# Splitting the expert weights into high and low parts: the high part now comes from casting DMAs on the GpSimd queue instead of ScalarE copies

A Trainium2 kernel in raw Bass, reviewed for correctness before it was run.

## The reference

~~~python
import numpy as np
import jax
import jax.numpy as jnp
def _softmax(x, axis=-1):
    return jax.nn.softmax(x, axis=axis)
def _gelu(x):
    return jax.nn.gelu(x, approximate=True)
def _silu(x):
    return jax.nn.silu(x)
def _sigmoid(x):
    return jax.nn.sigmoid(x)
def _layernorm(x, axis=-1, eps=1e-05):
    m = jnp.mean(x, axis=axis, keepdims=True)
    v = jnp.var(x, axis=axis, keepdims=True)
    return (x - m) / jnp.sqrt(v + eps)
def _scatter_add(tgt, idx, src, axis=0):
    return tgt.at[idx].add(src)
def _segment_sum(src, seg, n):
    return jax.ops.segment_sum(src, seg, n)
kernel_name = 'mk_adj_ffn_d1_adj_r2_c44228'
def setup_inputs(seed: int=0):
    np.random.seed(seed)
    _w = jnp.asarray
    def _rec_inputs():
        import jax
        import jax.numpy as jnp
        _gk = jax.random.key(seed)
        x = -0.0001546 + 1 * jax.random.normal(jax.random.fold_in(_gk, 1), (128, 128, 128), jnp.float32)
        _a = jax.random.bernoulli(jax.random.fold_in(_gk, 2), 0.125, (128, 128))
        _a = jnp.logical_or(_a, jnp.swapaxes(_a, -1, -2))
        _a = jnp.logical_or(_a, jnp.eye(128, dtype=bool))
        _af = _a.astype(jnp.float32)
        _af = _af * jax.random.uniform(jax.random.fold_in(_gk, 3), (128, 128), jnp.float32, 0.05, 0.999927)
        adj = _af
        return (x, adj)
    x, adj = _rec_inputs()
    def _L0_gnn_setup():
        import jax, jax.numpy as jnp
        import numpy as np
        B, N, D = (2048, 128, 128)
        key = jax.random.key(seed)
        ks = jax.random.split(key, 6)
        return {'label': jax.random.normal(ks[0], (B, N, D), dtype=jnp.float32), 'adj_in': jax.random.uniform(ks[1], (N, N), dtype=jnp.float32), 'adj_out': jax.random.uniform(ks[2], (N, N), dtype=jnp.float32), 'edge_bias': jnp.zeros((N, D), dtype=jnp.float32), 'gate_weight': jax.random.normal(ks[3], (D, 1), dtype=jnp.float32) * (6.0 / (D + 1)) ** 0.5, 'bias_gate': jnp.zeros((N, 1), dtype=jnp.float32), 'out_edge_bias': jnp.zeros((N, D), dtype=jnp.float32), 'out_gate_weight': jax.random.normal(ks[4], (D, 1), dtype=jnp.float32) * (6.0 / (D + 1)) ** 0.5, 'out_bias_gate': jnp.zeros((N, 1), dtype=jnp.float32), 'loop_gate': jax.random.normal(ks[5], (D, 1), dtype=jnp.float32) * (6.0 / (D + 1)) ** 0.5}
    _L0_gnn_all = _L0_gnn_setup()
    _L0_gnn_in = {k: v for k, v in _L0_gnn_all.items() if k in ('edge_bias', 'gate_weight', 'bias_gate', 'out_edge_bias', 'out_gate_weight', 'out_bias_gate', 'loop_gate')}
    del _L0_gnn_all
    def _L0_ffn_setup():
        import jax, jax.numpy as jnp
        import numpy as np
        TOP_K = 2
        key = jax.random.key(seed)
        ks = jax.random.split(key, 4)
        B, L, D, H, E = (8, 2048, 128, 512, 8)
        s = 0.02
        return {'x': jax.random.normal(ks[0], (B, L, D), jnp.float32), 'Wg': jax.random.normal(ks[1], (D, E), jnp.float32) * s, 'bg': jnp.zeros((E,), jnp.float32), 'W1': jax.random.normal(ks[2], (E, D, H), jnp.float32) * s, 'b1': jnp.zeros((E, H), jnp.float32), 'W2': jax.random.normal(ks[3], (E, H, D), jnp.float32) * s, 'b2': jnp.zeros((E, D), jnp.float32)}
    _L0_ffn_all = _L0_ffn_setup()
    _L0_ffn_in = {k: v for k, v in _L0_ffn_all.items() if k in ('Wg', 'bg', 'W1', 'b1', 'W2', 'b2')}
    del _L0_ffn_all
    return {'x': x, 'adj': adj, 'L0_gnn_edge_bias': _L0_gnn_in['edge_bias'], 'L0_gnn_gate_weight': _L0_gnn_in['gate_weight'], 'L0_gnn_bias_gate': _L0_gnn_in['bias_gate'], 'L0_gnn_out_edge_bias': _L0_gnn_in['out_edge_bias'], 'L0_gnn_out_gate_weight': _L0_gnn_in['out_gate_weight'], 'L0_gnn_out_bias_gate': _L0_gnn_in['out_bias_gate'], 'L0_gnn_loop_gate': _L0_gnn_in['loop_gate'], 'L0_ffn_Wg': _L0_ffn_in['Wg'], 'L0_ffn_bg': _L0_ffn_in['bg'], 'L0_ffn_W1': _L0_ffn_in['W1'], 'L0_ffn_b1': _L0_ffn_in['b1'], 'L0_ffn_W2': _L0_ffn_in['W2'], 'L0_ffn_b2': _L0_ffn_in['b2']}
def reference(x, adj, L0_gnn_edge_bias, L0_gnn_gate_weight, L0_gnn_bias_gate, L0_gnn_out_edge_bias, L0_gnn_out_gate_weight, L0_gnn_out_bias_gate, L0_gnn_loop_gate, L0_ffn_Wg, L0_ffn_bg, L0_ffn_W1, L0_ffn_b1, L0_ffn_W2, L0_ffn_b2):
    import jax
    import jax.numpy as jnp
    def _L0_gnn_ref(label, adj_in, adj_out, edge_bias, gate_weight, bias_gate, out_edge_bias, out_gate_weight, out_bias_gate, loop_gate):
        import jax, jax.numpy as jnp
        import numpy as np
        B, N, D = (2048, 128, 128)
        h = label
        origin = jax.lax.stop_gradient(jnp.where(adj_in <= 0, adj_in, 1.0))
        h_in = jnp.einsum('mn,bnd->bmd', origin * adj_in, h)
        in_gate = jnp.einsum('bnd,do->bno', h, gate_weight) + bias_gate
        msg_in = (h_in + edge_bias) * jax.nn.sigmoid(in_gate)
        h_out = jnp.einsum('mn,bnd->bmd', origin.T * adj_out, h)
        out_gate = jnp.einsum('bnd,do->bno', h, out_gate_weight) + out_bias_gate
        msg_out = (h_out + out_edge_bias) * jax.nn.sigmoid(out_gate)
        lp_gate = jnp.einsum('bnd,do->bno', h, loop_gate)
        msg_loop = h * jax.nn.sigmoid(lp_gate)
        return jax.nn.relu(msg_in + msg_out + msg_loop)
    def _L0_ffn_ref(x, Wg, bg, W1, b1, W2, b2):
        import jax, jax.numpy as jnp
        import numpy as np
        TOP_K = 2
        B, L, D = x.shape
        E = W1.shape[0]
        xf = x.reshape(-1, D)
        gate_logits = xf @ Wg + bg
        top_w, top_i = jax.lax.top_k(gate_logits, TOP_K)
        top_w = jax.nn.softmax(top_w, axis=-1)
        w_dense = jnp.sum(jax.nn.one_hot(top_i, E, dtype=xf.dtype) * top_w[..., None], axis=1)
        out = jnp.zeros_like(xf)
        for e in range(E):
            h = jax.nn.gelu(xf @ W1[e] + b1[e], approximate=False)
            out = out + w_dense[:, e:e + 1] * (h @ W2[e] + b2[e])
        return out.reshape(B, L, D)
    x = x + _L0_gnn_ref(_layernorm(x, axis=-1), adj, adj, L0_gnn_edge_bias, L0_gnn_gate_weight, L0_gnn_bias_gate, L0_gnn_out_edge_bias, L0_gnn_out_gate_weight, L0_gnn_out_bias_gate, L0_gnn_loop_gate)
    x = x + _L0_ffn_ref(_layernorm(x, axis=-1), L0_ffn_Wg, L0_ffn_bg, L0_ffn_W1, L0_ffn_b1, L0_ffn_W2, L0_ffn_b2)
    return x
_drawn_inputs = setup_inputs
def setup_inputs(seed=0):
    import zlib
    import numpy as np
    out = dict(_drawn_inputs(seed))
    spreads = {'L0_gnn_edge_bias': (0.0, 0.555),
     'L0_gnn_bias_gate': (0.0, 0.628),
     'L0_gnn_out_edge_bias': (0.0, 0.557),
     'L0_gnn_out_bias_gate': (0.0, 0.628),
     'L0_ffn_bg': (0.0, 0.554),
     'L0_ffn_b1': (0.0, 0.8),
     'L0_ffn_b2': (0.0, 0.351)}
    factors = {'L0_ffn_W1': 4.59, 'L0_ffn_W2': 4.187}
    for name, (base, spread) in spreads.items():
        noise = np.random.default_rng([zlib.crc32(name.encode()), seed]).standard_normal(out[name].shape)
        drawn = base * np.exp(spread * noise) if base else spread * noise
        out[name] = jnp.asarray(drawn.astype(out[name].dtype))
    for name, factor in factors.items():
        out[name] = (out[name] * factor).astype(out[name].dtype)
    return out
~~~

## The kernel before

This version passed the check below.

Parts that the change does not touch are left out, as marked.

~~~python
from contextlib import ExitStack
import concourse.bass as bass
from concourse import mybir
F32 = mybir.dt.float32
F32R = mybir.dt.float32r
BF16 = mybir.dt.bfloat16
I32 = mybir.dt.int32
U32 = mybir.dt.uint32
ALU = mybir.AluOpType
ACT = mybir.ActivationFunctionType
AX_X = mybir.AxisListType.X
P = 128
G = 8
E = 8
EPS = 1e-5
RSQRT_SEED = float(0x5F3759DF)
TILE = 256
BLK = TILE // P
ROW = 2 * P + 4
W_AT, NEXT_AT, TOKEN_AT = 2 * P, 2 * P + 2, 2 * P + 3
PASSES = 2
NREG = PASSES * E
BIG = float(1 << 23)
class Turn:
# ... lines 25 to 35 left out
    def real(self):
        return not isinstance(self.index, int) or 0 <= self.index < self.total
def wait_turn(eng, sem, each, turn, more):
    value = turn.group * (each * turn.unroll) + (each * turn.step + more)
    if not isinstance(value, int) or value > 0:
        eng.wait_ge(sem, value)
def wait_slot(eng, sems, each, turn, more):
# ... lines 43 to 56 left out
def program(nc, x, x_turned, adj, edges, gate_weights, gate_biases, Wg, bg, W1, W2, biases, out):
    N, NB, D = x.shape
    H = W1.shape[2]
    assert N == P and D == P and NB % (4 * G) == 0 and W1.shape[1] == E
    FC = H // P
    CHUNKS = NB // G
    TOKENS = NB * N
    NU = TOKENS // TILE + E - 2
    UNITS = PASSES * NU
    HIGH = (E - 2) * TOKENS
    NROWS = 2 * (E - 1) * TOKENS + TILE
    UA, UT = 4, 16
    WR, BR, GR, AHEAD = 2, 8, 16, 4
    EARLY = [2 * AHEAD, 3 * AHEAD]
    IN, BACK = 3, 4
    LATE = 1
    PART = CHUNKS - 4
    RING = 5
    assert CHUNKS % UA == 0 and E == 8 and NU <= P and 16 * NROWS < 1 << 24
    LAG = 6
    TURNS = CHUNKS + LAG
    CUT = NU // UT
    LOAD_SPANS = [(1, CUT), (CUT + 1, UNITS // UT)]
    def unit_at(k):
        return Turn(k // UT, k % UT, UT, UNITS)
    ALL = 48 * (UNITS // 48 + 1)
# ... lines 83 to 90 left out
    w_dram = nc.dram_tensor("w_split", (E, 2, P, 2 * H), F32).ap()
    rows = nc.dram_tensor("rows", (NROWS, ROW), F32).ap()
    out_rows = out.rearrange("b n d -> (b n) d")
    with ExitStack() as ctx:
        def sb(name, shape, dt=F32):
            return ctx.enter_context(nc.sbuf_tensor(name, list(shape), dt))
        def sem(name):
            return ctx.enter_context(nc.semaphore(name))
        bank = ctx.enter_context(nc.psum_tensor("bank", [P, 8, 512], F32))
# ... lines 100 to 179 left out
        b_t = sb("b_t", [P, BR, FC + 1])
        assert GR * BLK == 4 * G and (PART - 1) % RING == 1 and GR == 4 * AHEAD
        got = row[:, 1:5].rearrange("p r (s j) k -> p (r s) j k", j=BLK)
        got_i = got.bitcast(I32)
# ... lines 184 to 186 left out
        act_f = sb("act_f", [P, 2, FC, TILE])
        act_hi = sb("act_hi", [P, LATE + 1, FC, TILE], F32R)
        act_lo = sb("act_lo", [P, LATE + 1, FC, TILE], F32R)
        y_t = sb("y_t", [P, BACK, TILE])
        assert FC * TILE == 2 * H and WR == 2 and G * ROW >= 4 * H
        w_raw = []
        for held in (row[:, 3], row[:, 4]):
            w_raw += [held.rearrange("p g k -> p (g k)")[:, 2 * H * k:2 * H * (k + 1)] for k in range(2)]
        w_raw += [act_f[:, k].rearrange("p c m -> p (c m)") for k in range(2)]
        w_raw = [held.rearrange("p (e h) -> p e h", e=2) for held in w_raw] + [w_in[:, k] for k in range(2)]
        w_hi = [w_up[:, k] for k in range(E // 2)] + [held[:, k] for held in (w1_t, w2_t) for k in range(WR)]
        zero = ends_rep[:].rearrange("p i k t -> p (i k t)")[:, 0:ROW]
        ps_t = bank[:, 0:2, :].rearrange("p k (g m) -> p k g m", g=4)
        ps_in = bank[:, 2:4, :].rearrange("p k (g m) -> p k g m", g=4)
        ps_out = bank[:, 4:6, :].rearrange("p k (g m) -> p k g m", g=4)
        ps_gate = bank[:, 6, 0:4 * G].rearrange("p (g k) -> p g k", k=4)
        ps_mean = bank[:, 6, 0:3]
        ps_logit = bank[:, 7, 64:64 + G * E].rearrange("p (g e) -> p g e", e=E)
        ps_rank = bank[:, 6, 64:64 + NREG * G].rearrange("p (c g) -> p c g", g=G)
        ps_tot = bank[:, 7, 0:NREG].rearrange("p (k e) -> p k e", e=E)
        ps_part = bank[:, 7, NREG:2 * NREG].rearrange("p (k e) -> p k e", e=E)
        ps_table = bank[0:32, 5, 0:P]
        ps_ends = bank[:, 4, :].rearrange("p (i k t) -> p i k t", i=2, k=PASSES)
        def ps_h(t, half):
            return bank[:, (2 * t.index + half) % 3, :].rearrange("p (c m) -> p c m", m=TILE)
        def ps_y(t):
            return bank[:, 3 + t.slot(2), 0:TILE]
        def ps_o(t):
            return bank[:, bank_of_outputs(t.index), 0:TILE].rearrange("p (j m) -> p j m", j=BLK)
        def ps_x(t):
            return bank[:, bank_of_rows(t.index), 0:TILE]
        s_const = sem("pool_constants")
        s_iota = sem("iota_copies")
        s_small = sem("small_inputs_loaded")
        s_adjin = sem("adj_loaded")
        s_blank = sem("first_rows_of_regions_cleared")
        s_adjt = sem("adj_transposed")
        s_adjc = sem("adj_transposed_copied")
        s_adj = sem("adj_matrices_ready")
        s_x = [sem(f"x_loaded{i}") for i in range(4)]
        s_norms = sem("norms_ready")
        s_h = sem("h_ready")
        s_xt_in = [sem(f"turned_x_loaded{i}") for i in range(2)]
        s_mean = sem("means_of_gate_weights_in_psum")
        s_centred = sem("gate_weights_centred")
        s_gate = sem("gates_in_psum")
        s_gnorm = sem("gates_scaled")
        s_pin = sem("inner_products_in_psum")
        s_prod = sem("products_in_psum")
        s_oread = sem("outer_products_read")
        s_sig = sem("sigmoids_ready")
        s_tin = sem("t_in_ready")
        s_tout = sem("t_out_added")
        s_loop = sem("loop_terms_ready")
        s_x1 = sem("x1_ready")
        s_h2 = sem("h2_ready")
        s_h2t_ps = sem("h2T_in_psum")
        s_h2t = sem("h2T_copied")
        s_logit = sem("logits_in_psum")
        s_lsum = sem("logits_read")
        s_margin = sem("margins_ready")
        s_rw = sem("row_weights_ready")
        s_hot = sem("counts_of_chunk_ready")
        s_rank = sem("ranks_in_psum")
        s_rread = sem("ranks_read")
        s_slot = sem("rows_placed")
        s_row = [sem(f"row_scattered{i}") for i in range(4)]
        s_late = [sem(f"late_row_scattered{i}") for i in range(CHUNKS - PART)]
        s_land = sem("late_chunks_landed")
        s_dve = sem("dve_own")
        s_pool = sem("pool_own")
        s_tot = sem("totals_in_psum")
        s_ends = sem("ends_of_units_ready")
        s_ends_ps = sem("ends_on_all_partitions")
        s_part = sem("part_of_counts_ready")
        s_code = sem("unit_codes_ready")
        s_tab_ps = sem("unit_codes_transposed")
        s_tab = sem("unit_table_ready")
        s_pre = sem("first_weights_loaded")
        s_wl = [sem(f"w_staged{i}") for i in range(E)]
        s_whi = sem("w_hi_ready")
        s_wlo = sem("w_lo_ready")
        s_ws = sem("w_split_stored")
        s_wlo_out = sem("w_lo_of_row_slots_stored")
        s_w1 = [sem(f"first_layer_of_slot{i}") for i in range(WR)]
        s_w2 = [sem(f"second_layer_of_slot{i}") for i in range(WR)]
        s_bt = [sem(f"biases_of_slot{i}") for i in range(BR)]
        s_got = [sem(f"unit_rows_loaded{i}") for i in range(GR)]
        s_xt = sem("unit_transposed")
        s_inhi = sem("unit_hi")
        s_inlo = sem("unit_lo")
        s_mm1 = sem("hidden_in_psum")
        s_act = sem("gelu_done")
        s_hhi = sem("hidden_hi")
        s_hlo = sem("hidden_lo")
        s_mm2 = sem("expert_out_in_psum")
        s_y = sem("expert_out_copied")
        s_o = sem("outputs_transposed")
        s_done = sem("unit_summed")
        s_out = [sem(f"unit_rows_scattered{i}") for i in range(GR)]
        s_landed = sem("first_pass_units_landed")
        N_CONST = 19
        block = ctx.enter_context(nc.Block())
        @block.sync
        def _(sp):
            def load_x(t):
                if t.real:
                    wait_turn(sp, s_x1, 1, t.back(4), 1)
                    b = t.index * G
                    sp.dma_start(xs[:, t.slot(4)], x[:, bass.ds(b, G), :]).then_inc(s_x[t.slot(4)], 16)
                    wait_turn(sp, s_gate, 1, t, -1)
                    sp.dma_start(x_t[:, t.slot(2)], x_turned[:, bass.ds(b, G), :]).then_inc(s_xt_in[t.slot(2)], 16)
            def load_w(k):
                layer, e = k // (E // 2), 2 * (k % (E // 2))
                sp.dma_start(w_raw[k], (W1, W2)[layer][:, e:e + 2, :]).then_inc(s_wl[k], 16)
            def split_at(k):
                layer, e = k // (E // 2), 2 * (k % (E // 2))
                return w_dram[e:e + 2, layer].rearrange("e p h -> p e h")
            def store_hi(k):
                sp.wait_ge(s_whi, k + 1)
                sp.dma_start(split_at(k)[:, :, 0:H], w_hi[k].bitcast(F32)).then_inc(s_ws, 16)
            def store_lo(k):
                sp.wait_ge(s_wlo, k + 1)
                sp.dma_start(split_at(k)[:, :, H:2 * H], w_raw[k]).then_inc(s_wlo_out if k < 4 else s_ws, 16)
            def chunk_of(k):
                return Turn(k // UA, k % UA, UA, CHUNKS)
            def clear(first, until):
                for c in range(first, until):
                    sp.dma_start(rows[c * TOKENS:c * TOKENS + TILE].rearrange("(p j) k -> p j k", j=BLK),
                                 zero.unsqueeze(1).to_broadcast([P, BLK, ROW])).then_inc(s_blank, 16)
            load_x(chunk_of(0))
            sp.dma_start(adj_s[:], adj).then_inc(s_adjin, 16)
            load_x(chunk_of(1))
            for k in range(2):
                load_w(k)
            load_x(chunk_of(2))
            for k in range(2, 4):
                load_w(k)
            load_x(chunk_of(3))
            for k in range(4, E):
                load_w(k)
            load_x(chunk_of(4))
            for k in range(4):
                store_lo(k)
            load_x(chunk_of(5))
            clear(0, 7)
            load_x(chunk_of(6))
            clear(7, 2 * (E - 1))
            load_x(chunk_of(7))
            for k in range(4):
                store_hi(k)
            load_x(chunk_of(8))
            for k in range(4, E):
                store_lo(k)
            load_x(chunk_of(9))
            for k in range(4, E):
                store_hi(k)
            for k in range(10, CHUNKS):
                load_x(chunk_of(k))
            sp.wait_ge(s_ws, 16 * (2 * E - 4))
            sp.wait_ge(s_wlo_out, 16 * 4)
            for k in range(WR):
                for layer, dst in enumerate((w1_t, w2_t)):
                    sp.dma_start(dst[:, k].bitcast(F32).rearrange("p k h -> p (k h)"), w_dram[0, layer]).then_inc(s_pre, 16)
            sp.wait_ge(s_blank, 16 * 2 * (E - 1))
            sp.wait_ge(s_pre, 16 * 2 * WR)
            sp.wait_ge(s_tab, 1)
            MOST = 16 * (NROWS - 2 * TILE) + 2 * E - 1
            def entries(column, first, n, most, least=0):
                _, values = nc.values_load_multi_w_load_instructions(
                    table[column:column + 1, bass.ds(first, n)], engines=[mybir.EngineType.SP], min_val=least, max_val=most,
                    skip_runtime_bounds_check_because="VectorE makes the table's entries from counts that lie in these bounds")
                return values
            def codes(first, n):
                k = int(not isinstance(first, int) or first >= NU)
                return entries(k, first - k * NU, n, MOST)
            def rows_in(t, both):
                if t.real:
                    at = sp.snap(both >> 4, min_val=0, max_val=NROWS - TILE)
                    g = t.slot(GR)
                    wait_slot(sp, s_out, 16 * BLK, t, 0)
                    sp.dma_start(got[:, g].rearrange("p j k -> p (j k)"),
                                 rows[bass.ds(at, TILE)].rearrange("(p j) k -> p (j k)", j=BLK)).then_inc(s_got[g], 16)
            def layer_in(t, code_, layer):
                if t.real:
                    held, new = sp.snap(code_ & 8, min_val=0, max_val=8), sp.snap(code_ & 7, min_val=0, max_val=E - 1)
                    k = t.slot(WR)
                    dst, sems = ((w1_t, s_w1), (w2_t, s_w2))[layer]
                    sp.to_reg(new)
                    with sp.If_ne(sp.to_reg(held), 8):
                        if layer == 0:
                            wait_turn(sp, s_mm1, 2, t, 2 - 2 * WR)
                        else:
                            wait_turn(sp, s_mm2, 1, t, 1 - WR)
                        sp.dma_start(dst[:, k].bitcast(F32).rearrange("p k h -> p (k h)"),
                                     w_dram[bass.ds(new, 1), layer].rearrange("a p h -> (a p) h")).then_inc(sems[k], 16)
                    with sp.Else():
                        wait_slot(sp, sems, 16, t, 0)
                        sp.sem_inc(sems[k], 16)
            def biases_in(t, code_):
# ... lines 387 to 415 left out
                    if k + AHEAD < EARLY[0]:
                        ready(k + AHEAD)
                    elif k + AHEAD == EARLY[0]:
                        sp.wait_ge(s_land, CHUNKS - PART + 1)
                    rows_in(unit_at(k + AHEAD), now[k])
            def second_pass(until):
                early = entries(PASSES + 1, 0, AHEAD, MOST)
                needs = entries(2 * PASSES, 0, EARLY[1], NU + 1, 1)
                for k in range(AHEAD):
                    sp.wait_ge(s_landed, needs[k] & 127)
                    rows_in(unit_at(NU + k), early[k])
                now = codes(NU, until - NU + 1)
                layer_in(unit_at(NU), now[0], 0)
                biases_in(unit_at(NU), now[0])
                for k in range(until - NU):
                    step(unit_at(NU + k), now[k], now[k + 1], rows_too=False)
                    if k + AHEAD < EARLY[1]:
                        sp.wait_ge(s_landed, needs[k + AHEAD] & 127)
                    else:
                        sp.wait_ge(s_landed, NU + 1)
                    rows_in(unit_at(NU + k + AHEAD), now[k])
            def group(g, k):
                now = entries(k, g * UT - k * NU, UT + 1, MOST)
                for i in range(UT):
                    step(Turn(g, i, UT, UNITS), now[i], now[i + 1])
            def written_out(first, until):
                n = min(until + 1, (first // NU + 1) * NU) - first
                now = codes(first, n)
                for k in range(first, until):
                    i = k - first
                    step(unit_at(k), now[i], now[i + 1] if i + 1 < n else None, rows_too=k + AHEAD < NU or k >= NU)
            first_pass(LOAD_SPANS[0][0] * UT)
            with sp.Fori(*LOAD_SPANS[0]) as g:
                group(g, 0)
            written_out(LOAD_SPANS[0][1] * UT, NU)
            second_pass(LOAD_SPANS[1][0] * UT)
            with sp.Fori(*LOAD_SPANS[1]) as g:
                group(g, 1)
            written_out(LOAD_SPANS[1][1] * UT, UNITS)
            for i in range(GR):
                sp.wait_ge(s_out[i], 16 * BLK * ((UNITS + GR - 1 - i) // GR))
        @block.gpsimd
        def _(pool):
            own = Own(pool, s_pool)
            pool.memset(ident[:], 0.0).then_inc(s_const, 1)
            pool.memset(ones_b[:], 1.0).then_inc(s_const, 1)
            pool.memset(keep[:], 1.0).then_inc(s_const, 1)
            pool.memset(mean_m[:], 1.0 / D).then_inc(s_const, 1)
            pool.memset(zero, 0.0).then_inc(s_const, 1)
            pool.memset(keep_c[:], 1.0).then_inc(s_const, 1)
            pool.memset(region[:], 0.0).then_inc(s_const, 1)
            pool.memset(code[:], 0.0).then_inc(s_const, 1)
            pool.iota(iota_i[:], pattern=[[1, E]], base=0, channel_multiplier=0).then_inc(s_const, 1)
            pool.iota(node_i[:], pattern=[[0, 1]], base=0, channel_multiplier=1).then_inc(s_const, 1)
            pool.iota(token_of[:], pattern=[[N, NB]], base=0, channel_multiplier=1).then_inc(s_const, 1)
            pool.iota(slot_i[:], pattern=[[1, BLK]], base=0, channel_multiplier=BLK).then_inc(s_const, 1)
            for k in range(PASSES):
                pool.memset(start_f[:, k:k + 1], float(k * HIGH - TOKENS) + 7 / 16).then_inc(s_const, 1)
            pool.wait_ge(s_const, 14)
            pool.affine_select(out=ident[:], in_=ident[:], pattern=[[-1, P]], compare_op=ALU.not_equal,
                               fill=1.0, base=0, channel_multiplier=1).then_inc(s_const, 1)
            pool.affine_select(out=before[:], in_=ones_b[:], pattern=[[1, P]], compare_op=ALU.is_gt,
                               fill=0.0, base=0, channel_multiplier=-1).then_inc(s_const, 1)
            pool.memset(keep[:, :, 0:1], 0.0).then_inc(s_const, 1)
            pool.memset(keep_c[:, :, 0:1], 0.0).then_inc(s_const, 1)
            for e in range(1, E):
                own(pool.memset(region[0:1, e, :], float(e * TOKENS)))
                own(pool.memset(region[0:1, E + e, :], float(HIGH + e * TOKENS)))
            own.sync()
            pool.memset(iota_i[:, 0:1], 0).then_inc(s_const, 1)
            def scatter_rows(t):
                if t.real:
                    wait_turn(pool, s_slot, 1, t, 1)
                    wait_turn(pool, s_rw, 1, t, 1)
                    r = t.index % RING
                    landing = s_row[t.index % 4] if t.index < PART else s_late[t.index - PART]
                    for b in range(G):
                        pool.indirect_dma_start(out=rows, out_offset=bass.IndirectOffsetOnAxis(ap=slot_low[:, r, b:b + 1], axis=0),
                                                in_=row[:, r, b, :], in_offset=None, bounds_check=NROWS - 1,
                                                oob_is_err=False).then_inc(landing, 16)
            def split_lo(k):
                pool.wait_ge(s_whi, k + 1)
                for e in range(2):
                    last = pool.tensor_tensor(w_raw[k][:, e].bitcast(F32R), w_raw[k][:, e], w_hi[k][:, e].bitcast(F32), ALU.subtract)
                last.then_inc(s_wlo, 1)
            for k in range(E):
                split_lo(k)
            pool.sem_inc(s_landed, 1)
            pool.sem_inc(s_land, 1)
            pool.wait_ge(s_blank, 16 * 2 * (E - 1))
            for k in range(CHUNKS + 1):
                scatter_rows(Turn(k // UA, k % UA, UA, CHUNKS))
                if k > PART:
                    pool.wait_ge(s_late[k - 1 - PART], 16 * G)
                    pool.sem_inc(s_land, 1)
            def landed(t):
                wait_slot(pool, s_out, 16 * BLK, t, 16 * BLK)
                pool.sem_inc(s_landed, 1)
            def scatter(t):
                second = t.index >= NU
                if not second and t.back(3).real:
                    landed(t.back(3))
                if t.index == NU:
                    for k in (3, 2, 1):
                        landed(t.back(k))
                wait_turn(pool, s_done, 1, t, 1)
                g = t.slot(GR)
                for j in range(BLK):
                    at = bass.IndirectOffsetOnAxis(ap=to_row[:, g, j:j + 1], axis=0)
                    if second:
                        pool.indirect_dma_start(out=out_rows, out_offset=at, in_=got[:, g, j, P:2 * P], in_offset=None,
                                                bounds_check=TOKENS - 1, oob_is_err=False).then_inc(s_out[g], 16)
                    else:
                        pool.indirect_dma_start(out=rows, out_offset=at, in_=got[:, g, j, :], in_offset=None,
                                                bounds_check=NROWS - 1, oob_is_err=False).then_inc(s_out[g], 16)
            for k in range(UNITS):
                scatter(unit(k))
        @block.scalar
        def _(act):
            act.dma_start(gate_w[:], gate_weights).then_inc(s_small, 16)
            act.dma_start(eb[:], edges).then_inc(s_small, 16)
            act.dma_start(gate_b[:], gate_biases).then_inc(s_small, 16)
            act.dma_start(wg_s[:], Wg).then_inc(s_small, 16)
            act.dma_start(bg_s[:], bg.partition_broadcast(P)).then_inc(s_small, 16)
            def split_hi(k):
                act.wait_ge(s_wl[k], 16)
                for e in range(2):
                    last = act.activation(w_hi[k][:, e], w_raw[k][:, e], ACT.Copy)
                last.then_inc(s_whi, 1)
            def gates(t):
                if t.real:
                    if isinstance(t.index, int) and t.index == 0:
                        act.wait_ge(s_small, 16 * 5)
                    wait_turn(act, s_gnorm, 1, t, 1)
                    wait_turn(act, s_tout, 2, t, -2)
                    for k in range(3):
                        bias = gate_b[:, k:k + 1] if k < 2 else 0.0
                        last = act.activation(sig[:, t.slot(2), k, :], gate[:, k, :], ACT.Sigmoid, bias=bias)
                    last.then_inc(s_sig, 1)
            def times_in(t, halves):
                if t.real:
                    wait_turn(act, s_sig, 1, t, 1)
                    for k in halves:
                        wait_turn(act, s_pin, 2, t, k + 1)
                        wait_turn(act, s_oread, 2, t, k - 1)
                        for b in range(4 * k, 4 * k + 4):
                            last = act.activation(t_in[:, b, :], ps_in[:, k, b % 4, :], ACT.Copy, scale=sig[:, t.slot(2), 0, b:b + 1])
                        last.then_inc(s_tin, 1)
            def loop_terms(t, k):
                if t.real:
                    wait_turn(act, s_tout, 2, t, k - 1)
                    for b in range(4 * k, 4 * k + 4):
                        last = act.activation(t_loop[:, b, :], hs[:, t.slot(2), b, :], ACT.Copy, scale=sig[:, t.slot(2), 2, b:b + 1])
                    last.then_inc(s_loop, 1)
            def norm1(t, turn_):
                if t.real:
                    wait_turn(act, s_norms, 1, turn_, 0)
                    wait_turn(act, s_prod, 2, t, -2)
                    wait_turn(act, s_tout, 2, t, -2)
                    for b in range(G):
                        last = act.activation(hs[:, t.slot(2), b, :], xs[:, t.slot(4), b, :], ACT.Identity,
                                              scale=rstd[:, 0, b:b + 1], bias=shift[:, 0, b:b + 1])
                        if b % 4 == 3:
                            last.then_inc(s_h, 1)
            def norm2(t, turn_):
                if t.real:
                    wait_turn(act, s_norms, 1, turn_, 0)
                    for b in range(G):
                        last = act.activation(row[:, t.index % RING, b, 0:P], row[:, t.index % RING, b, P:2 * P], ACT.Identity,
                                              scale=rstd[:, 1, b:b + 1], bias=shift[:, 1, b:b + 1])
                        if b % 4 == 3:
                            last.then_inc(s_h2, 1)
            def copy_t(t, s_from, s_done_, dst, s_free):
                if t.real:
                    wait_turn(act, s_free, 1, t, 0)
                    for k in range(2):
                        wait_turn(act, s_from, 2, t, k + 1)
                        act.activation(dst[:, 4 * k:4 * k + 4, :], ps_t[:, k], ACT.Copy).then_inc(s_done_, 1)
            def row_weights(t):
                if t.real:
                    wait_turn(act, s_margin, 1, t, 1)
                    act.activation(row[:, t.index % RING, :, W_AT], margin[:], ACT.Sigmoid)
                    act.activation(row[:, t.index % RING, :, W_AT + 1], margin[:], ACT.Sigmoid, scale=-1.0).then_inc(s_rw, 1)
            def turn(t):
                norm1(t.back(1), t)
                gates(t.back(1))
                times_in(t.back(2), [1])
                loop_terms(t.back(2), 0)
                norm2(t.back(4), t)
                loop_terms(t.back(2), 1)
                times_in(t.back(1), [0])
                copy_t(t.back(4), s_h2t_ps, s_h2t, h2T, s_logit)
                row_weights(t.back(5))
                if isinstance(t.index, int) and 1 <= t.index <= 4:
                    for k in range(2 * t.index - 2, 2 * t.index):
                        split_hi(k)
            act.wait_ge(s_const, N_CONST)
            act.activation(warm[:], start_f[:], ACT.Sigmoid)
            act.activation(ident_r[:], ident[:], ACT.Copy).then_inc(s_adj, 1)
            for k in range(TURNS):
                turn(Turn(k // UA, k % UA, UA, CHUNKS))
            act.activation(warm[:], start_f[:], ACT.Gelu)
            def tile_hi(t):
                wait_turn(act, s_xt, 1, t, 1)
                act.activation(in_hi[:, t.slot(IN)], ps_x(t), ACT.Copy).then_inc(s_inhi, 1)
            def gelu(t):
                s, w = t.slot(2), t.slot(BR)
                wait_turn(act, s_hlo, 1, t, -1)
                wait_slot(act, s_bt, 16, t, 16)
                for half in range(2):
                    wait_turn(act, s_mm1, 2, t, half + 1)
                    for i in range(2):
                        c = 2 * half + i
                        last = act.activation(act_f[:, s, c, :], ps_h(t, half)[:, i, :], ACT.Gelu, bias=b_t[:, w, c:c + 1])
                    last.then_inc(s_act, 1)
            def copy_y(t):
                w = t.slot(BR)
                wait_turn(act, s_mm2, 1, t, 1)
                wait_turn(act, s_o, 1, t, 1 - BACK)
                act.activation(y_t[:, t.slot(BACK), :], ps_y(t), ACT.Identity, bias=b_t[:, w, FC:FC + 1]).then_inc(s_y, 1)
            for p in range(PASSES):
                units = of_pass(p)
                for k in units[:IN]:
                    tile_hi(unit(k))
                for k in units:
                    gelu(unit(k))
                    if k - LATE - 1 in units:
                        copy_y(unit(k - LATE - 1))
                    if k + IN in units:
                        tile_hi(unit(k + IN))
                for k in units[-LATE - 1:]:
                    copy_y(unit(k))
        @block.vector
        def _(dve):
            own = Own(dve, s_dve)
            dve.wait_ge(s_const, N_CONST)
            dve.tensor_copy(iota_f[:], iota_i[:]).then_inc(s_iota, 1)
            dve.tensor_copy(node_f[:, 0:1], node_i[:]).then_inc(s_iota, 1)
            dve.tensor_scalar(node_f[:, 1:2], node_i[:], float(AHEAD), None, ALU.add).then_inc(s_iota, 1)
            dve.tensor_scalar(node_f[:, 2:3], node_i[:], -float(WR), None, ALU.add).then_inc(s_iota, 1)
            dve.tensor_copy(slot_f[:], slot_i[:]).then_inc(s_iota, 1)
            def matrices():
                dve.wait_ge(s_adjc, 1)
                own(dve.scalar_tensor_tensor(out=tmp_m[:, 1, :], in0=adj_s[:], scalar=0.0, in1=adj_s[:], op0=ALU.is_le, op1=ALU.mult))
                own.sync()
                own(dve.scalar_tensor_tensor(out=tmp_m[:, 0, :], in0=adj_t[:], scalar=0.0, in1=adj_t[:], op0=ALU.is_le, op1=ALU.mult))
                own.sync()
                own(dve.scalar_tensor_tensor(out=adj_out[:], in0=adj_s[:], scalar=0.0, in1=tmp_m[:, 1, :], op0=ALU.is_gt, op1=ALU.add))
                own(dve.scalar_tensor_tensor(out=adj_in[:], in0=adj_t[:], scalar=0.0, in1=tmp_m[:, 0, :], op0=ALU.is_gt, op1=ALU.add))
                own.sync()
                own(dve.tensor_tensor(tmp_m[:, 0, :], adj_in[:], adj_t[:], ALU.mult))
                own(dve.tensor_tensor(tmp_m[:, 1, :], adj_out[:], adj_t[:], ALU.mult))
                own.sync()
                dve.tensor_copy(adj_in[:], tmp_m[:, 0, :]).then_inc(s_adj, 1)
                dve.tensor_copy(adj_out[:], tmp_m[:, 1, :]).then_inc(s_adj, 1)
                dve.wait_ge(s_small, 16 * 5)
                for k in range(2):
                    src = eb[:, k, :].unsqueeze(1).to_broadcast([P, 4, P])
                    own(dve.tensor_copy(eb_hi[:, k], src))
                    own.sync()
                    dve.tensor_tensor(eb_lo[:, k], src, eb_hi[:, k].bitcast(F32), ALU.subtract).then_inc(s_adj, 1)
            def centre():
                dve.wait_ge(s_mean, 1)
                dve.tensor_tensor(gate_wc[:], gate_w[:], ps_mean, ALU.subtract).then_inc(s_centred, 1)
            def place_ranks(t):
                if t.real:
                    wait_turn(dve, s_rank, 1, t, 1)
                    dve.tensor_tensor(ranked[:], ps_rank, hot[:, :, 1:G + 1], ALU.mult).then_inc(s_rread, 1)
            def place_rows(t):
                if t.real:
                    dve.tensor_copy(row_i[:, t.index % RING, :, TOKEN_AT], token_of[:, bass.ds(t.index * G, G)])
                    by_pass = ranked[:].rearrange("p (k e) g -> p k g e", e=E)
                    wait_turn(dve, s_rread, 1, t, 1)
                    with nc.allow_low_precision(reason="whole numbers, one of them not zero"):
                        dve.tensor_reduce(slot_low[:, t.index % RING, :], by_pass[:, 0], AX_X, ALU.add)
                        dve.tensor_reduce(row_i[:, t.index % RING, :, NEXT_AT], by_pass[:, 1], AX_X, ALU.add).then_inc(s_slot, 1)
            def turn(t, before_):
# ... lines 693 to 726 left out
                def times_out(b):
                    if mid.real:
                        if b % 4 == 0:
                            wait_turn(dve, s_prod, 2, mid, b // 4 + 1)
                            wait_turn(dve, s_tin, 2, mid, b // 4 + 1)
                        if two.real and b == 0:
                            wait_turn(dve, s_x1, 1, two, 1)
                        ins = dve.scalar_tensor_tensor(out=t_sum[:, b, :], in0=ps_out[:, b // 4, b % 4, :],
# ... lines 735 to 953 left out
            def sum_up(t):
                g, second = t.slot(GR), int(t.index >= NU)
                wait_turn(dve, s_o, 1, t, 1)
                at = TOKEN_AT if second else NEXT_AT
# ... lines 958 to 978 left out
        def _(pe):
# ... lines 980 to 991 left out
            def product(t, k, dst, w, e, s_free, s_dst):
                if t.real:
                    wait_turn(pe, s_h, 2, t, k + 1)
                    if isinstance(t.index, int) and t.index == 0:
                        pe.wait_ge(s_adj, 5)
                    wait_turn(pe, s_free, 2, t, k - 1)
# ... lines 998 to 1129 left out
def laid_out(x, adj, L0_gnn_edge_bias, L0_gnn_gate_weight, L0_gnn_bias_gate, L0_gnn_out_edge_bias, L0_gnn_out_gate_weight,
             L0_gnn_out_bias_gate, L0_gnn_loop_gate, L0_ffn_Wg, L0_ffn_bg, L0_ffn_W1, L0_ffn_b1, L0_ffn_W2, L0_ffn_b2):
    import numpy as np
    x, W1, W2 = (np.asarray(a) for a in (x, L0_ffn_W1, L0_ffn_W2))
    E_, D, H = W1.shape
    b1 = np.asarray(L0_ffn_b1).reshape(E_, H // P, P).transpose(0, 2, 1)
    return {
# ... lines 1137 to 1143 left out
        "bg": L0_ffn_bg,
        "W1": W1.transpose(1, 0, 2),
        "W2": W2.reshape(E_, H // P, P, D).transpose(2, 0, 1, 3).reshape(P, E_, H),
        "biases": np.concatenate([b1, np.asarray(L0_ffn_b2)[:, :, None]], axis=2),
    }
def kernel(**inputs):
# ... lines 1150 to 1155 left out
    for name, a in laid_out(**inputs).items():
        a = _np.ascontiguousarray(a)
        arrays[f"in_{name}_dram"] = a
        args.append(nc.dram_tensor(f"in_{name}_dram", a.shape, _mybir.dt.from_np(a.dtype), kind="ExternalInput").ap())
    shape = inputs["x"].shape
    args.append(nc.dram_tensor("out_0_dram", shape, _mybir.dt.float32, kind="ExternalOutput").ap())
# ... lines 1162 to 1165 left out
~~~

## The change

The kernel splits W1 and W2 into a float32r high part and a float32r remainder, so that the expert matmuls can run on float32r operands with little loss. This version takes the rounding copies off ScalarE, which is busy with the first phase. Eight DMAs on the GpSimd queue read the weights from DRAM and cast them into `w_hi`. Two alternating semaphores let the cast of one piece run while GpSimd subtracts the piece before it.

~~~diff
--- before.py
+++ after.py
@@ -263,9 +263,9 @@
         s_tab_ps = sem("unit_codes_transposed")
         s_tab = sem("unit_table_ready")
         s_pre = sem("first_weights_loaded")
         s_wl = [sem(f"w_staged{i}") for i in range(E)]
-        s_whi = sem("w_hi_ready")
+        s_whi = [sem(f"w_hi_cast{i}") for i in range(2)]
         s_wlo = sem("w_lo_ready")
         s_ws = sem("w_split_stored")
         s_wlo_out = sem("w_lo_of_row_slots_stored")
         s_w1 = [sem(f"first_layer_of_slot{i}") for i in range(WR)]
@@ -302,9 +302,9 @@
             def split_at(k):
                 layer, e = k // (E // 2), 2 * (k % (E // 2))
                 return w_dram[e:e + 2, layer].rearrange("e p h -> p e h")
             def store_hi(k):
-                sp.wait_ge(s_whi, k + 1)
+                sp.wait_ge(s_whi[k % 2], 16 * (k // 2 + 1))
                 sp.dma_start(split_at(k)[:, :, 0:H], w_hi[k].bitcast(F32)).then_inc(s_ws, 16)
             def store_lo(k):
                 sp.wait_ge(s_wlo, k + 1)
                 sp.dma_start(split_at(k)[:, :, H:2 * H], w_raw[k]).then_inc(s_wlo_out if k < 4 else s_ws, 16)
@@ -492,15 +492,22 @@
                     for b in range(G):
                         pool.indirect_dma_start(out=rows, out_offset=bass.IndirectOffsetOnAxis(ap=slot_low[:, r, b:b + 1], axis=0),
                                                 in_=row[:, r, b, :], in_offset=None, bounds_check=NROWS - 1,
                                                 oob_is_err=False).then_inc(landing, 16)
+            def cast_hi(k):
+                layer, e = k // (E // 2), 2 * (k % (E // 2))
+                pool.wait_ge(s_wl[k], 16)
+                pool.dma_start(w_hi[k], (W1, W2)[layer][:, e:e + 2, :]).then_inc(s_whi[k % 2], 16)
             def split_lo(k):
-                pool.wait_ge(s_whi, k + 1)
+                pool.wait_ge(s_whi[k % 2], 16 * (k // 2 + 1))
                 for e in range(2):
                     last = pool.tensor_tensor(w_raw[k][:, e].bitcast(F32R), w_raw[k][:, e], w_hi[k][:, e].bitcast(F32), ALU.subtract)
                 last.then_inc(s_wlo, 1)
             for k in range(E):
-                split_lo(k)
+                cast_hi(k)
+                if k > 0:
+                    split_lo(k - 1)
+            split_lo(E - 1)
             pool.sem_inc(s_landed, 1)
             pool.sem_inc(s_land, 1)
             pool.wait_ge(s_blank, 16 * 2 * (E - 1))
             for k in range(CHUNKS + 1):
@@ -536,13 +543,8 @@
             act.dma_start(eb[:], edges).then_inc(s_small, 16)
             act.dma_start(gate_b[:], gate_biases).then_inc(s_small, 16)
             act.dma_start(wg_s[:], Wg).then_inc(s_small, 16)
             act.dma_start(bg_s[:], bg.partition_broadcast(P)).then_inc(s_small, 16)
-            def split_hi(k):
-                act.wait_ge(s_wl[k], 16)
-                for e in range(2):
-                    last = act.activation(w_hi[k][:, e], w_raw[k][:, e], ACT.Copy)
-                last.then_inc(s_whi, 1)
             def gates(t):
                 if t.real:
                     if isinstance(t.index, int) and t.index == 0:
                         act.wait_ge(s_small, 16 * 5)
@@ -605,11 +607,8 @@
                 loop_terms(t.back(2), 1)
                 times_in(t.back(1), [0])
                 copy_t(t.back(4), s_h2t_ps, s_h2t, h2T, s_logit)
                 row_weights(t.back(5))
-                if isinstance(t.index, int) and 1 <= t.index <= 4:
-                    for k in range(2 * t.index - 2, 2 * t.index):
-                        split_hi(k)
             act.wait_ge(s_const, N_CONST)
             act.activation(warm[:], start_f[:], ACT.Sigmoid)
             act.activation(ident_r[:], ident[:], ACT.Copy).then_inc(s_adj, 1)
             for k in range(TURNS):
~~~

## The check

The check is the build for the chip, then a run in the instruction-level simulator with its race detector on. The run must end, and the outputs must be finite and agree with the reference within bounds. The ways it can end:

A. it passes
B. a data race: two accesses to the same memory (SBUF, PSUM or DRAM) that nothing orders, a PSUM bank conflict among them
C. a semaphore race: a wait that different increments can meet, or an increment or clear that is not ordered with a wait and can change what the wait sees
D. deadlock or hang: instructions wait on each other for ever, whether the build finds the cycle, the simulator stops, or the run times out
E. NaN or inf turns up in an output or on the way
F. wrong values: finite, but they differ from the reference by more than the check allows
G. a read of memory that was never written or still holds another tile's data, or an access out of bounds
H. the build refuses the kernel: no space, an operand or instruction that the hardware rules do not allow, or a check of the builder such as low-precision accumulation
I. the chip stops the program with an error

## The review, before the run

**Cast legality.** `pool.dma_start(w_hi[k], (W1, W2)[layer][:, e:e + 2, :])` has an fp32 source and a float32r destination. The Trainium skill's DMA page allows a cast only on the GpSimd path and counts any float32r destination as a cast. The queue is therefore the right one. The SP transfers still use `.bitcast(F32)`, so they do not cast.

**Shapes.** `laid_out` gives both weights as [P, E, H], so the source is [128, 2, 512]. `w_hi[k]` is [P, 2, H], because `store_hi` writes it to `split_at(k)[:, :, 0:H]`. Each partition reads one contiguous 4 KiB run from the same slice that `load_w` stages, so the high part and `w_raw` come from the same numbers.

**`s_whi` counts.** Even k use `s_whi[0]` and odd k use `s_whi[1]`, with thresholds of 16, 32, 48 and 64.
- The Pool order is cast0, cast1, split0, cast2, split1, cast3, split2, and so on to cast7, split6, split7.
- Cast k+2 is issued after split k, which waits for `16 * (k // 2 + 1)` on the same semaphore. Two casts in flight therefore never share a semaphore.
- Partial increments of a later cast cannot satisfy an earlier wait, neither the one in `split_lo` nor the one in `store_hi`.
- SP may arrive late and find 64, which still satisfies the wait for 16.

**`w_raw`.** SP fills it, and Pool now waits on `s_wl[k]` itself in `cast_hi`, before `split_lo(k)`. This replaces the ordering that used to come through ScalarE. The in-place subtraction raises `s_wlo`, and `store_lo` waits for `k + 1`. Row slots 3 and 4 are still released through `s_wlo_out`. ScalarE no longer reads staging, so no reader is left unordered.

**`w_hi`.** The cast writes it, and both readers (`split_lo` and `store_hi`) wait on its completion.
- `w1_t` and `w2_t` are overwritten only after `s_ws` reaches `16 * (2 * E - 4)` = 192. That is eight high stores plus four low stores, so the count is right.
- Pool's read of `w_hi[4..7]` precedes `s_wlo`, hence `store_lo`, hence that wait.
- The cast of `w_up` can now start earlier than the ScalarE copy at the end of turn 1. That is safe if `w_up` has no phase-one use. Its definition is not shown, and an alias is the residual risk.

**Deadlock.** `split_lo(3)` now sits behind `cast_hi(4)`, which needs `s_wl[4]`. SP issues `load_w(4..7)` before `load_x(4)` and before its first `store_lo`, so the earliest wait on `s_wlo` comes after every weight load. `load_x(3)` needs two gate results, and chunks 0 and 1 need nothing from Pool beyond the constants. Pool reaches its scatters no later in dependency order than before, when it waited for all eight ScalarE copies.

**ScalarE.** Removing `split_hi` drops its waits on `s_wl`. Later writes to `act_f` in `gelu` wait on `s_mm1`. That needs weights loaded by SP after SP passed `s_ws` and `s_wlo_out`, so no needed ordering is lost.

**Resources.** The change adds one semaphore, for about 127 in total. It adds no SBUF and touches no PSUM.

**Numerics.** If the cast rounds in a different direction from ScalarE, the subtraction takes the difference and high plus low still restores the weight. If the cast copied bits unrounded, the remainder would be zero. Any rounding in the matmul would then go uncorrected, at float32r precision. Routing would survive, since it does not use W1 or W2.

**Least trusted place.** The float32r cast inside the DMA deserves the least trust, because all of the remainder's value depends on it rounding. The skill's wording treats it as a real cast.

Chances: A 76%, B 5%, C 3%, D 2%, E 1%, F 6%, G 1%, H 5%, I 1%.

Forecast: A

## The result

The version passed the check. It also gave the right result on a Trainium2 chip.

## An earlier try

An earlier version of this change failed with a semaphore race:

~~~text
SemaphoreRace: Pool (I-4320) waits for semaphore $166 w_hi_ready >= 16, which can be met by Pool (I-4316) (incremented it to 16) and also by Pool (I-4318) (incremented it to 32): on hardware the wait may pass after either.
~~~

From that version to this one:

~~~diff
--- before.py
+++ after.py
@@ -258,19 +258,19 @@
         s_tot = sem("totals_in_psum")
         s_ends = sem("ends_of_units_ready")
         s_ends_ps = sem("ends_on_all_partitions")
         s_part = sem("part_of_counts_ready")
         s_code = sem("unit_codes_ready")
         s_tab_ps = sem("unit_codes_transposed")
         s_tab = sem("unit_table_ready")
         s_pre = sem("first_weights_loaded")
         s_wl = [sem(f"w_staged{i}") for i in range(E)]
-        s_whi = sem("w_hi_ready")
+        s_whi = [sem(f"w_hi_cast{i}") for i in range(2)]
         s_wlo = sem("w_lo_ready")
         s_ws = sem("w_split_stored")
         s_wlo_out = sem("w_lo_of_row_slots_stored")
         s_w1 = [sem(f"first_layer_of_slot{i}") for i in range(WR)]
         s_w2 = [sem(f"second_layer_of_slot{i}") for i in range(WR)]
         s_bt = [sem(f"biases_of_slot{i}") for i in range(BR)]
         s_got = [sem(f"unit_rows_loaded{i}") for i in range(GR)]
         s_xt = sem("unit_transposed")
         s_inhi = sem("unit_hi")
@@ -297,19 +297,19 @@
                     wait_turn(sp, s_gate, 1, t, -1)
                     sp.dma_start(x_t[:, t.slot(2)], x_turned[:, bass.ds(b, G), :]).then_inc(s_xt_in[t.slot(2)], 16)
             def load_w(k):
                 layer, e = k // (E // 2), 2 * (k % (E // 2))
                 sp.dma_start(w_raw[k], (W1, W2)[layer][:, e:e + 2, :]).then_inc(s_wl[k], 16)
             def split_at(k):
                 layer, e = k // (E // 2), 2 * (k % (E // 2))
                 return w_dram[e:e + 2, layer].rearrange("e p h -> p e h")
             def store_hi(k):
-                sp.wait_ge(s_whi, 16 * (k + 1))
+                sp.wait_ge(s_whi[k % 2], 16 * (k // 2 + 1))
                 sp.dma_start(split_at(k)[:, :, 0:H], w_hi[k].bitcast(F32)).then_inc(s_ws, 16)
             def store_lo(k):
                 sp.wait_ge(s_wlo, k + 1)
                 sp.dma_start(split_at(k)[:, :, H:2 * H], w_raw[k]).then_inc(s_wlo_out if k < 4 else s_ws, 16)
             def chunk_of(k):
                 return Turn(k // UA, k % UA, UA, CHUNKS)
             def clear(first, until):
                 for c in range(first, until):
                     sp.dma_start(rows[c * TOKENS:c * TOKENS + TILE].rearrange("(p j) k -> p j k", j=BLK),
@@ -490,21 +490,21 @@
                     r = t.index % RING
                     landing = s_row[t.index % 4] if t.index < PART else s_late[t.index - PART]
                     for b in range(G):
                         pool.indirect_dma_start(out=rows, out_offset=bass.IndirectOffsetOnAxis(ap=slot_low[:, r, b:b + 1], axis=0),
                                                 in_=row[:, r, b, :], in_offset=None, bounds_check=NROWS - 1,
                                                 oob_is_err=False).then_inc(landing, 16)
             def cast_hi(k):
                 layer, e = k // (E // 2), 2 * (k % (E // 2))
                 pool.wait_ge(s_wl[k], 16)
-                pool.dma_start(w_hi[k], (W1, W2)[layer][:, e:e + 2, :]).then_inc(s_whi, 16)
+                pool.dma_start(w_hi[k], (W1, W2)[layer][:, e:e + 2, :]).then_inc(s_whi[k % 2], 16)
             def split_lo(k):
-                pool.wait_ge(s_whi, 16 * (k + 1))
+                pool.wait_ge(s_whi[k % 2], 16 * (k // 2 + 1))
                 for e in range(2):
                     last = pool.tensor_tensor(w_raw[k][:, e].bitcast(F32R), w_raw[k][:, e], w_hi[k][:, e].bitcast(F32), ALU.subtract)
                 last.then_inc(s_wlo, 1)
             for k in range(E):
                 cast_hi(k)
                 if k > 0:
                     split_lo(k - 1)
             split_lo(E - 1)
             pool.sem_inc(s_landed, 1)
~~~

## Why

**What changed in kind.** The old producer was a ScalarE instruction that added 1 to `s_whi`. The new producer is a DMA that finishes later than its issue, and two of these are open at once. The loop runs `cast_hi(k)` and then `split_lo(k - 1)`, so the Pool order is cast 0, cast 1, split 0, cast 2, split 1, and so on.

**The earlier try decides the semaphore.** It used one semaphore with `16 * (k + 1)`. The first Pool wait on that semaphore, for 16, is in `split_lo(0)`, after cast 0 and cast 1 have both been issued. The report names exactly that: the wait `>= 16` "can be met by" one instruction that raises the count to 16 "and also by" one that raises it to 32.

By those values the two are cast 0 and cast 1. The Trainium skill's page "DMA: Bandwidth & Descriptors" says that the 16 is made of separate +1 posts from engines that finish independently. Eight posts from each cast would then pass the wait while cast 0 is still landing.

**Why two semaphores suffice.** Cast k raises `s_whi[k % 2]`, and the next cast on that semaphore is k+2. In Pool order split k comes before cast k+2, and split k waits `s_whi[k % 2], 16 * (k // 2 + 1)`.

When cast k+2 is issued, cast k has therefore posted all 16. At that moment the semaphore holds exactly `16 * (k // 2 + 1)`. SP's `store_hi(k)` uses the same threshold and is covered by the same fact: any higher count also means that cast k has landed.

**Small slips (not run).**
- Issuing two casts ahead would put casts k and k+2 in flight on one semaphore again.
- Keeping `16 * (k + 1)` with two semaphores would hang. In code order `split_lo(1)` stands before `cast_hi(3)`. It would wait for 32 on `s_whi[1]`, which holds 16 until cast 3.
- Dropping `pool.wait_ge(s_wl[k], 16)` would leave the subtraction's read of `w_raw[k]` unordered with the SP load. The cast itself reads DRAM and proves nothing about staging.

**Reuse of buffers.** `w_hi[4..7]` lie in `w1_t` and `w2_t`. SP overwrites these after `sp.wait_ge(s_ws, 16 * (2 * E - 4))`. That is 192, or eight high stores and four low stores of 16 each. The low stores wait on `s_wlo`, so Pool's reads are over as well.

**Progress.** In SP's order `load_w(4..7)` stand before `load_x(4)` and before the first `store_lo`. Pool's wait on `s_wl[4]`, which now stands before `split_lo(3)`, can be met without anything from `split_lo(3)`.

**Values.** The cast reads the same slice `(W1, W2)[layer][:, e:e + 2, :]` that `load_w` stages. The low part is `w_raw` minus the stored high part, so a different rounding in the cast goes into the remainder.

**Not settled.** How the casting DMA rounds is not shown; only the outputs were compared. The definition of `w_up` is in lines left out. No printed writer of row slots 3 and 4 on ScalarE or VectorE waits on `s_wlo_out`: `norm2` and `row_weights` show no such wait, and parts of VectorE's code are left out. The clean run supports both points, but the text does not show them. Whether ScalarE's relief saves time is also not shown.

## On a chip

This version gave the right result on a Trainium2 chip, so the float32r cast from the GpSimd queue works there within the bounds. A simulator pass alone would have left open how the chip's DMA rounds in that cast; nothing shown states the rounding. One right run does not show every interleaving of the per-engine increments of two casts, so safety against them rests on the waits in the code.

## The review in hindsight

The forecast was right. The deciding step was to write out the Pool order and conclude that "Two casts in flight therefore never share a semaphore". That is the exact property the earlier try lacked, and the review checked it for both `split_lo` and `store_hi`. The count of 192 on `s_ws` and the place of `load_w(4..7)` before the first `store_lo` also hold up.

One statement went beyond the printed code: "Row slots 3 and 4 are still released through `s_wlo_out`." The only wait on that semaphore in the text is SP's `sp.wait_ge(s_wlo_out, 16 * 4)`. The printed ScalarE writers of those row slots, `norm2` and `row_weights`, show no wait on it, and parts of VectorE's code are left out, so this deserved the same reservation that the review gave to `w_up`.

The cast was named the least trusted place. In the earlier try the reported fault was not the cast but its semaphore, which the review had worked out with numbers.

## What to carry to other kernels

When a compute instruction is replaced by a DMA as producer, check more than the step from 1 to 16: write out the issue order and see whether two of the DMAs can be in flight on one semaphore. If they can, a threshold below the total of all of them can be met by a mix of their increments. Where a wait is for less than that total, give each DMA in flight its own semaphore, and show that a semaphore's next DMA is issued only after a wait for the full count of the one before. Then recount each wait's threshold per semaphore, on every engine that waits.
